# A change to a kernel

A Trainium2 kernel in Tile. Each change is traced through the code before it is run; then its result is given, and at the end why.

## The inputs

From the reference program:

~~~python
kernel_name = 'mk_perceiver_d1_seqx_r4_3a2d67'
~~~

The reference program's inputs, by name, type and shape:

~~~text
x: float32 [64, 64, 256]
ctx_1024: float32 [64, 256, 256]
L0_xattn_Wq: float32 [256, 256]
L0_xattn_bq: float32 [256]
L0_xattn_Wk: float32 [256, 256]
L0_xattn_bk: float32 [256]
L0_xattn_Wv: float32 [256, 256]
L0_xattn_bv: float32 [256]
L0_xattn_Wo: float32 [256, 256]
L0_xattn_bo: float32 [256]
L0_attn_w_qkv: float32 [256, 768]
L0_attn_b_qkv: float32 [768]
L0_attn_w_out: float32 [256, 256]
L0_attn_b_out: float32 [256]
L0_ffn_w_gate: float32 [1024, 256]
L0_ffn_w_up: float32 [1024, 256]
L0_ffn_w_down: float32 [256, 1024]
~~~

## The kernel

This version passes the check below. Lines that stand in the diff are not repeated here, as marked.

~~~python
from contextlib import ExitStack
import concourse.bass as bass
import concourse.tile as tile
from concourse import mybir
from concourse._compat import with_exitstack
F32 = mybir.dt.float32
BF16 = mybir.dt.bfloat16
AF = mybir.ActivationFunctionType
ALU = mybir.AluOpType
AX = mybir.AxisListType
PSUM = bass.MemoryType.PSUM
P = 128
D = 256
H = 16
E = D // H
KC = D // P
NJ = P // (2 * E)
B = 64
T = 64
S = 256
SC = S // P
G = 8
NG = B // G
NT = G * T
NI = NT // P
# ... lines 26 to 32 stand in the diff
def tile_perceiver(ctx: ExitStack, tc: tile.TileContext, a: dict, out: bass.AP):
    nc = tc.nc
    order = ctx.enter_context(ExitStack())
    const = ctx.enter_context(tc.tile_pool(name="const", bufs=1))
    io = ctx.enter_context(tc.tile_pool(name="io", bufs=3))
    act = ctx.enter_context(tc.tile_pool(name="act", bufs=2))
    att = ctx.enter_context(tc.tile_pool(name="att", bufs=2))
    small = ctx.enter_context(tc.tile_pool(name="small", bufs=4))
    ps_sc = ctx.enter_context(tc.tile_pool(name="ps_sc", bufs=1, space=PSUM))
    ps_mm = ctx.enter_context(tc.tile_pool(name="ps_mm", bufs=4, space=PSUM))
    def mm_tile(name, dtype=F32):
        return ps_mm.tile([P, 512 if dtype == F32 else 1024], dtype, tag="mm", name=name)
    def constant(name, dtype=F32, eng=None):
        src = a[name]
        t = const.tile(list(src.shape), dtype, name=name)
        (eng or nc.scalar).dma_start(t, src)
        return t
    def load_x(g):
        t = io.tile([P, NI, D], F32, tag="x", name=f"x_{g}", bufs=4)
        nc.sync.dma_start(t, a["x"][g])
        return t
    def load_ctx(bp):
        t = io.tile([P, KC, 2 * S], F32, tag="cT", name=f"cT_{bp}", bufs=2)
        nc.sync.dma_start(t, a["ctx"][bp])
        return t
    cTs = {0: load_ctx(0)}
    wT = {n: constant("w" + n, eng=nc.sync) for n in "kv"}
    bkc = constant("bk_c")
    xs = {0: load_x(0)}
    ident = constant("ident")
    wT["q"] = constant("wq", eng=nc.sync)
# ... lines 64 to 71 stand in the diff
    bvc, bv2c = constant("bv_c"), constant("bv2_c")
    brow = att.tile([P, 2, D], F32, tag="PT", name="brow")
    for i, name in enumerate(("bo_r", "bo2_r")):
        nc.scalar.dma_start(brow[:, i, :], a[name])
    xs[1] = load_x(1)
    wqkv = constant("wqkv", eng=nc.sync)
    wout = constant("wout", eng=nc.sync)
    ident16 = const.tile([P, P], BF16, name="ident16")
# ... lines 80 to 87 stand in the diff
    nc.gpsimd.memset(ones, 1.0)
    def query_bias(col, name):
        t = const.tile([P, KC, 2], F32, name=name)
        for hg in range(KC):
            nc.vector.tensor_scalar(t[:, hg, :], qpar, col[:, hg:hg + 1], None, ALU.mult)
        return t
    bqm, bqm2 = query_bias(bqc, "bqm"), query_bias(bqkc, "bqm2")
    def out_bias(w, vcol, brow, name):
        rep = att.tile([P, KC, P], F32, tag="PS", name=f"rep_{name}")
        nc.vector.tensor_copy(rep, vcol.unsqueeze(2).to_broadcast([P, KC, P]))
        pm = mm_tile(f"ob_{name}")
        for kc in range(KC):
            nc.tensor.matmul(pm[:, 0:D], rep[:, kc, :], w[:, kc, :], start=(kc == 0),
                             stop=(kc == KC - 1))
# ... lines 102 to 114 stand in the diff
        flat = raw.rearrange("p c d -> p (c d)")
        part = small.tile([P, 1], F32, tag="wpart", name=f"wpart_{name}")
        nc.vector.tensor_reduce(part, flat, AX.X, ALU.add, apply_absolute_value=True)
        total = mm_tile(f"wtotal_{name}")
        nc.tensor.matmul(total[:, 0:1], ones, part, start=True, stop=True)
        unit = const.tile([P, 1], F32, name=f"unit_{name}")
        nc.vector.tensor_scalar(unit, total[:, 0:1], 1.0 / (P * ni * no), EPS, ALU.mult, ALU.max)
        scale = small.tile([P, 1], F32, tag="wscale", name=f"wscale_{name}")
        nc.vector.reciprocal(scale, unit)
        nc.vector.tensor_scalar(flat, flat, scale, MAGIC, ALU.mult, ALU.add)
        nc.vector.tensor_scalar(flat, flat, MAGIC + 1.0, MAGIC - 1.0, ALU.min, ALU.max)
        t = const.tile([P, ni, no], BF16, name=f"wq_{name}")
        nc.gpsimd.tensor_scalar(t.rearrange("p c d -> p (c d)"), flat, MAGIC, None, ALU.subtract)
        return t, unit
    def ln_stats(src, name, mv, tiles):
        for i in tiles:
            st = small.tile([P, 6], F32, tag="st", name=f"st_{name}_{i}")
            nc.vector.bn_stats(st, src[:, i, :])
            nc.vector.bn_aggr(mv[:, i, :], st)
    def ln_rstd(mv, name):
        var = small.tile([P, NI], F32, tag="var", name=f"var_{name}")
        nc.gpsimd.tensor_scalar(var, mv[:, :, 1], EPS, None, ALU.add)
        y = small.tile([P, NI], F32, tag="rstd", name=f"rstd_{name}")
        nc.gpsimd.tensor_tensor(y, var, mhalf, ALU.pow)
        t = small.tile([P, NI], F32, tag="newton", name=f"newton_{name}")
        nc.gpsimd.tensor_tensor(t, y, y, ALU.mult)
# ... lines 141 to 155 stand in the diff
    def transposed(src, name, t, kc):
        pt = mm_tile(f"tp_{name}_{kc}")
        for i in range(NI):
            nc.tensor.transpose(pt[:, i * P:(i + 1) * P], src[:, i, kc * P:(kc + 1) * P], ident)
        nc.scalar.copy(t[:, kc, :], pt)
    def features(w, c0, src, name):
        pm = mm_tile(name)
        for kc in range(KC):
            nc.tensor.matmul(pm, w[:, kc, c0:c0 + P], src[:, kc, :], start=(kc == 0),
                             stop=(kc == KC - 1))
        return pm
    def queries(w, bias, xnT, name, qm, hg):
        pm = features(w, hg * P, xnT, f"q_{name}_{hg}")
        for h in range(2):
            nc.scalar.activation(qm[:, hg, :, h, :], pm.rearrange("p (b q) -> p b q", q=T),
                                 AF.Identity, bias=bias[:, hg, h:h + 1], scale=qpar[:, h:h + 1])
    def keys(w, c0, bias, src, name, kT, hg):
        pm = features(w, c0 + hg * P, src, f"k_{name}_{hg}")
        nc.scalar.activation(kT[:, hg, :], pm, AF.Identity, bias=bias)
    def values(w, c0, src, name, v, i0):
        pm = mm_tile(f"v_{name}_{i0}")
        for i in range(2):
            for kc in range(KC):
                nc.tensor.matmul(pm[:, i * D:(i + 1) * D],
                                 src[:, kc, (i0 + i) * P:(i0 + i + 1) * P],
                                 w[:, kc, c0:c0 + D], start=(kc == 0), stop=(kc == KC - 1))
        nc.scalar.copy(v[:, i0:i0 + 2, :], pm.rearrange("p (i d) -> p i d", d=D))
    def add_projected(w, yT, xg, name, i):
        pm = mm_tile(f"o_{name}_{i}")
        for kc in range(KC):
            nc.tensor.matmul(pm[:, 0:D], yT[:, kc, i * P:(i + 1) * P], w[:, kc, :], start=(kc == 0),
                             stop=(kc == KC - 1))
        later.append((0.5, lambda: nc.vector.tensor_tensor(xg[:, i, :], pm[:, 0:D], xg[:, i, :],
                                                           ALU.add)))
# ... lines 190 to 244 stand in the diff
        for hg in range(KC):
            for c in range(SC):
# ... lines 247 to 253 stand in the diff
                nc.tensor.matmul(av[2 * E * j:2 * E * (j + 1), D + hg * P:D + (hg + 1) * P],
                                 ones[:, 0:2 * E], pS[:, j, hg, :], start=True, stop=True)
        a4 = av.rearrange("p (c h q) -> p c h q", h=2, q=T)
        t = small.tile([P, 2 * KC, T], F32, tag="keep", name=f"keep_{n}", bufs=2)
        nc.scalar.activation(t, a4[:, :, 0, :], AF.Copy, scale=par[:, 0:1])
        later.append((1.4, lambda: cross_out(n, a4, t, yT)))
    def cross_out(n, a4, t, yT):
# ... lines 261 to 267 stand in the diff
        nm = f"s{g}"
        d, s, pTs = {}, {}, {}
        def add_cross(i):
            if not i:
                d["mv"] = moments(nm)
            add_projected(wT["o"], yTa, xg, f"a{g}", i)
            later_stats(xg, nm, d["mv"], (i,))
# ... lines 275 to 281 stand in the diff
            transposed(d["xn"], nm, d["xnT"], kc)
        def query(hg):
            if not hg:
                d["qm"] = act.tile([P, KC, G, 2, T], F32, tag="sqm", name=f"sqm_{g}", bufs=1)
            queries(wqkv, bqm2, d["xnT"], nm, d["qm"], hg)
        def key(hg):
            if not hg:
                d["kT"] = act.tile([P, KC, NT], F32, tag="skT", name=f"skT_{g}", bufs=1)
            keys(wqkv, D, bqkc[:, KC + hg:KC + hg + 1], d["xnT"], nm, d["kT"], hg)
        def value(i0):
            if not i0:
                d["v"] = act.tile([P, NI, D], F32, tag="sv", name=f"sv_{g}", bufs=1)
            values(wqkv, 2 * D, d["xnT"], nm, d["v"], i0)
        def scores(hg, j0):
            scs = [mm_tile(f"ssc_{g}_{hg}_{j0 + i}") for i in range(2)]
            for b in range(G):
                for h in range(2):
                    for i in range(2):
                        r = slice(2 * E * (j0 + i), 2 * E * (j0 + i + 1))
                        nc.tensor.matmul(scs[i][h * T:(h + 1) * T, b * T:(b + 1) * T],
                                         d["qm"][r, hg, b, h, :], d["kT"][r, hg, b * T:(b + 1) * T],
                                         start=True, stop=True)
            for i in range(2):
                later.append((1.4, lambda i=i: masked(hg, j0 + i, scs[i])))
        def masked(hg, j, sc):
            k = f"{nm}_{hg}_{j}"
            t = s[hg, j] = att.tile([P, G, T], F32, tag="s", name=f"s_{k}", bufs=4)
            nc.vector.tensor_tensor(t, sc.rearrange("p (b k) -> p b k", k=T),
                                    causal.unsqueeze(1).to_broadcast([P, G, T]), ALU.add)
            mx = small.tile([P, G], F32, tag="smax", name=f"smax_{k}")
            nc.vector.tensor_reduce(mx, t, AX.X, ALU.max)
            nc.gpsimd.tensor_tensor(t, t, mx.unsqueeze(2).to_broadcast([P, G, T]), ALU.subtract)
        def exps(hg, j0):
            for j in (j0, j0 + 1):
                nc.scalar.activation(s[hg, j], s[hg, j], AF.Exp)
        def normalise(hg, j0):
            for j in (j0, j0 + 1):
                later.append((0.85, lambda j=j: divided(hg, j)))
        def divided(hg, j):
            t = s[hg, j]
            tot = small.tile([P, G], F32, tag="stot", name=f"stot_{nm}_{hg}_{j}")
            nc.vector.reduce_sum(tot, t, axis=AX.X)
            nc.vector.reciprocal(tot, tot)
            nc.gpsimd.tensor_tensor(t, t, tot.unsqueeze(2).to_broadcast([P, G, T]), ALU.mult)
        def transpose(hg, j0):
            for j in (j0, j0 + 1):
                t = s.pop((hg, j))
                pt = mm_tile(f"stp_{g}_{hg}_{j}")
                for bp in range(G // 2):
                    nc.tensor.transpose(pt[:, bp * P:(bp + 1) * P],
                                        t[:, 2 * bp:2 * bp + 2, :].rearrange("p b k -> p (b k)"),
                                        ident)
                pT = pTs[hg, j] = att.tile([P, G // 2, P], F32, tag="spT", name=f"spT_{g}_{hg}_{j}",
                                           bufs=4)
                nc.scalar.copy(pT.rearrange("p b n -> p (b n)"), pt)
        def product(hg):
            if not hg:
                d["yT"] = act.tile([P, KC, NT], F32, tag="yT", name=f"yT_{nm}", bufs=3)
            av = [mm_tile(f"sav_{g}_{hg}_{bl}") for bl in range(2)]
            for bp in range(G // 2):
                for bl in range(2):
                    r = slice(bl * T, (bl + 1) * T)
                    for j in range(NJ):
                        d0 = hg * P + 2 * E * j
                        nc.tensor.matmul(av[bl][2 * E * j:2 * E * (j + 1), bp * P:(bp + 1) * P],
                                         d["v"][r, bp, d0:d0 + 2 * E], pTs[hg, j][r, bp, :], start=True,
                                         stop=True)
            for bl in range(2):
                a4 = av[bl].rearrange("p (bp h q) -> p bp h q", h=2, q=T)
                t = small.tile([P, G // 2, T], F32, tag="skeep", name=f"skeep_{g}_{hg}_{bl}", bufs=2)
                nc.scalar.activation(t, a4[:, :, 0, :], AF.Copy, scale=par[:, 0:1])
                later.append((0.5, lambda bl=bl, a4=a4, t=t: keep(hg, bl, a4, t)))
        def keep(hg, bl, a4, t):
            y4 = d["yT"][:, hg, :].rearrange("p (bp bl q) -> p bp bl q", bl=2, q=T)
            nc.vector.scalar_tensor_tensor(y4[:, :, bl, :], a4[:, :, 1, :], par[:, 1:2], t, ALU.mult,
                                           ALU.add)
        def add_self(i):
            if not i:
# ... lines 360 to 380 stand in the diff
        nc.vector.tensor_reduce(amax, src, AX.X, ALU.max, apply_absolute_value=True)
        nc.vector.tensor_scalar(amax, amax, EPS, None, ALU.max)
        scale = small.tile([P, k], F32, tag=f"qscale{k}", name=f"qscale_{name}")
        nc.vector.reciprocal(scale, amax)
        nc.vector.tensor_scalar(scale, scale, 127.0, None, ALU.mult)
        unit = small.tile([P, k], F32, tag=f"qunit{k}", name=f"qunit_{name}")
        nc.vector.tensor_scalar(unit, amax, 1.0 / 127.0, None, ALU.mult)
        return scale, unit
    def ffn(g, xg):
# ... lines 390 to 411 stand in the diff
                for kc in range(KC):
                    o = (i * KC + kc) * P
                    nc.tensor.transpose(pt[:, o:o + P], d["q"][:, i, kc * P:(kc + 1) * P], ident16)
            qT = d["qT"] = act.tile([P, NI, KC, P], BF16, tag="qT", name=f"qT_{nm}", bufs=1)
            nc.scalar.copy(qT.rearrange("p i k n -> p (i k n)"), pt)
        def gate_up(i, n0):
            gate, up = mm_tile(f"gate_{nm}_{i}_{n0}"), mm_tile(f"up_{nm}_{i}_{n0}")
            for w, pm in ((wg, gate), (wu, up)):
                for kc in range(KC):
                    nc.tensor.matmul(pm, d["qT"][:, i, kc, :], w[:, kc, n0:n0 + 512],
# ... lines 422 to 442 stand in the diff
                nc.tensor.transpose(pt[:, k * P:(k + 1) * P], hqs[i][:, k * P:(k + 1) * P], ident16)
            t = hqs[i] = act.tile([P, FC, P], BF16, tag="hqT", name=f"hqT_{nm}_{i}")
            nc.scalar.copy(t.rearrange("p k n -> p (k n)"), pt)
        def down(i):
            pm = mm_tile(f"down_{nm}_{i}")
            for k in range(FC):
                nc.tensor.matmul(pm[:, 0:D], hqs[i][:, k, :], wd[:, k, :], start=(k == 0),
                                 stop=(k == FC - 1))
            later.append((0.5, lambda: nc.vector.scalar_tensor_tensor(
                xg[:, i, :], pm[:, 0:D], units[i], xg[:, i, :], ALU.mult, ALU.add)))
        def first_half(i):
            if i >= 2 and i - 2 < NI:
                round_hidden(i - 2)
            if i < NI:
                gate_up(i, 0)
            if i >= 3:
                down(i - 3)
        def second_half(i):
            if i < NI:
                gate_up(i, 512)
            if 0 < i <= NI:
                later.append((2.1, lambda: scale_hidden(i - 1)))
            if i >= 2:
# ... lines 466 to 478 stand in the diff
    ready = [0, 0]
    place = [0]
    later = []
    owner = [None]
    def flush(us=1e9):
        while later and us > 0:
            t, f = later.pop(0)
            us -= t
            f()
    def run(k):
        if any(o == k for o in owner[1:]):
            flush()
            del owner[1:]
        _, _, f = streams[k].pop(0)
        had = len(later)
        f()
        if len(later) > had:
# ... lines 496 to 512 stand in the diff
            run(k)
            flush()
    def begin(k, steps):
        if not streams[k]:
            ready[k] = place[0]
        streams[k] += steps
        count[k] = len(steps)
    mvs = {}
    qms, kTs, vs, yTs = {}, {}, {}, {}
    def prepare(g):
        nm = f"a{g}"
        mv = moments(nm)
        for i0 in range(0, NI, 2):
            later_stats(xs[g], nm, mv, (i0, i0 + 1))
# ... lines 527 to 533 stand in the diff
            transposed(xn, nm, xnT, kc)
        qms[g] = act.tile([P, KC, G, 2, T], F32, tag="qm", name=f"qm_{g}")
        yTs[g] = act.tile([P, KC, NT], F32, tag="yT", name=f"yT_a{g}", bufs=3)
        yield
        for hg in range(KC):
            queries(wT["q"], bqm, xnT, nm, qms[g], hg)
            if g:
                add_bias(xs[g], bo_r, 2 * hg)
            yield
    def project(bp, half):
        if half == 0:
            kTs[bp] = att.tile([P, KC, 2 * S], F32, tag="kT", name=f"kT_{bp}")
        if half < 2:
            keys(wT["k"], 0, bkc[:, half:half + 1], cTs[bp], f"a{bp}", kTs[bp], half)
        if half == 2:
            vs[bp] = att.tile([P, 2 * SC, D], F32, tag="v", name=f"v_{bp}")
        if half >= 2:
            values(wT["v"], 0, cTs[bp], f"a{bp}", vs[bp], 2 * (half - 2))
        if half == 3 and bp + 2 < B // 2:
            cTs[bp + 2] = load_ctx(bp + 2)
    order.enter_context(tc.manual_schedule(engines={
        mybir.EngineType.PE, mybir.EngineType.Activation, mybir.EngineType.DVE,
        mybir.EngineType.Pool}))
    first = prepare(0)
    for _ in range(3):
        next(first)
        flush()
    for half in range(4):
# ... lines 562 to 598 stand in the diff
                    run(1)
            if g:
                xs[g + 1] = load_x(g + 1)
            ahead = prepare(g + 1)
        if n == 0:
            bo2_r = out_bias(wout, bv2c, brow[:, 1, :], "bo_r2")
        elif n == 1:
            for i0 in range(0, NI, 2):
                add_bias(xs[0], bo_r, i0)
        elif n == 2:
            wg, g_unit = load_quantised("gate", KC, FF, nc.sync)
        elif n == 4:
# ... lines 611 to 627 stand in the diff
    def tiles(w):
        return w.reshape(w.shape[0] // P, P, w.shape[1]).transpose(1, 0, 2)
    def column(v):
        return v.reshape(-1, P).T
    def row(v):
        return np.broadcast_to(v, (P, v.shape[0]))
# ... lines 634 to 641 stand in the diff
        "ctx": f("ctx_1024").reshape(B // 2, 2 * S, KC, P).transpose(0, 3, 2, 1),
# ... lines 643 to 650 stand in the diff
        "bqk_c": column(bqkv[:2 * D]), "bv2_c": column(bqkv[2 * D:]),
        "bo2_r": row(f("L0_attn_b_out")),
        "wqkv": tiles(f("L0_attn_w_qkv")), "wout": tiles(f("L0_attn_w_out")),
        "wgate": tiles(f("L0_ffn_w_gate").T), "wup": tiles(f("L0_ffn_w_up").T),
        "wdown": tiles(f("L0_ffn_w_down").T),
    }
    for n in "qkvo":
        r["w" + n] = tiles(f("L0_xattn_W" + n).T)
    return {k: np.ascontiguousarray(v) for k, v in r.items()}
def kernel(**inputs):
    import concourse.bacc as _bacc
    import concourse.tile as _tile
    from concourse import mybir as _mybir
    from concourse.bass_utils import run_bass_kernel_spmd as _run
    nc = _bacc.Bacc("TRN2", target_bir_lowering=False, num_devices=1)
    arrays, args = {}, {}
    for name, arr in _layouts(inputs).items():
        arrays[f"in_{name}_dram"] = arr
        args[name] = nc.dram_tensor(f"in_{name}_dram", arr.shape, _mybir.dt.from_np(arr.dtype),
                                    kind="ExternalInput").ap()
    out = nc.dram_tensor("out_0_dram", (NG, P, NI, D), F32, kind="ExternalOutput").ap()
    with _tile.TileContext(nc) as tc:
        tile_perceiver(tc, args, out)
    r = _run(nc, [arrays], core_ids=[0])
    got = r.results[0]["out_0_dram"].reshape(NG, P, NI, D)
    return got.transpose(0, 2, 1, 3).reshape(B, T, D)
~~~

## The check

Each version is built for the chip and then run in the instruction-level simulator with its race detector on. The run must end, and the outputs must be finite and agree with the reference within bounds. A version can fail by a data race, a semaphore race, a deadlock, NaN or inf, wrong values, a read of memory that it has not written, or a refusal by the build. The simulator fills memory that was never written with NaN and refuses most reads of bytes that still belong to an earlier tile. Tile gives a tile its slot at its first write; tiles of one tag take their slots in the order in which the code first writes them, while other ready work may be reordered; a deadlock over slots is found when the kernel is built. The race detector takes semaphore waits and drains, with what follows from them, as order. Queue order serves between TensorE's matmuls and transposes, except in the row-tile case below; on another engine it does not order a compute instruction's write after an earlier compute instruction's read, whatever the distance. It also counts as data races, when nothing orders them, two engines on one PSUM bank and 32-partition quadrant, reads included; two matmuls from different row tiles of one tiling mode into one bank and quadrant; and two Pool instructions in which different Q7 cores both read or both write the same 16 partitions, the cores being counted from each operand's start partition. A wait on an engine's compute instruction covers its earlier compute instructions. Most reads of SBUF or PSUM bytes last written under another tensor's name are refused, padding included.

## Change 1, to the kernel above

~~~diff
--- before.py
+++ after.py
@@ -26,7 +26,6 @@
 FF = 1024
 FC = FF // P
 MAGIC = 12582912.0
-NQ = 2 * T // 32
 NEG = -3.0e38
 EPS = 1e-5
 @with_exitstack
@@ -64,8 +63,8 @@
     par = constant("par")
     qpar = constant("qpar")
     bqc, bqkc = constant("bq_c"), constant("bqk_c")
-    mask = constant("mask")
-    term = constant("term")
+    bqc, bqkc = constant("bq_c"), constant("bqk_c")
+    sel = constant("sel", BF16)
     cTs[1] = load_ctx(1)
     wT["o"] = constant("wo", eng=nc.sync)
     causal = constant("causal")
@@ -80,8 +79,6 @@
     nc.vector.tensor_copy(ident16, ident)
     magic = const.tile([P, 1], F32, name="magic")
     nc.gpsimd.memset(magic, MAGIC)
-    unmagic = const.tile([P, 1], F32, name="unmagic")
-    nc.gpsimd.memset(unmagic, -MAGIC)
     mhalf = const.tile([P, NI], F32, name="mhalf")
     nc.gpsimd.memset(mhalf, -0.5)
     ones = const.tile([P, P], F32, name="ones")
@@ -102,13 +99,11 @@
         t = const.tile([P, D], F32, name=name)
         nc.vector.tensor_tensor(t, pm[:, 0:D], brow, ALU.add)
         return t
-    ones16 = const.tile([P, P], BF16, name="ones16")
-    nc.gpsimd.memset(ones16, 1.0)
-    m3s = []
+    msl = []
     for i in range(2):
-        t = const.tile([P, NJ, 4, KC * NQ], F32, name=f"m3_{i}")
+        t = const.tile([P, NJ, 32], BF16, name=f"msl_{i}")
         nc.gpsimd.memset(t, 0.0)
-        m3s.append(t)
+        msl.append(t)
     def load_quantised(name, ni, no, eng):
         raw = att.tile([P, ni, no], F32, tag="PT", name=f"wffn_{name}")
         eng.dma_start(raw, a["w" + name])
@@ -141,15 +136,12 @@
         nc.gpsimd.tensor_tensor(t, t, var, ALU.mult)
         nc.gpsimd.tensor_scalar(t, t, -0.5, 1.5, ALU.mult, ALU.add)
         nc.gpsimd.tensor_tensor(y, y, t, ALU.mult)
-        b = small.tile([P, NI], F32, tag="shift", name=f"shift_{name}")
-        nc.gpsimd.tensor_tensor(b, y, mv[:, :, 0], ALU.mult)
-        nc.gpsimd.tensor_scalar(b, b, -1.0, None, ALU.mult)
-        return y, b
-    def ln_apply(src, y, b, name):
-        xn = act.tile([P, NI, D], F32, tag="xn", name=f"xn_{name}")
+        return y
+    def ln_apply(src, mv, y, name):
+        xn = act.tile([P, NI, D], F32, tag="xn", name=f"xn_{name}", bufs=2)
         for i in range(NI):
-            nc.scalar.activation(xn[:, i, :], src[:, i, :], AF.Identity, bias=b[:, i:i + 1],
-                                 scale=y[:, i:i + 1])
+            nc.vector.tensor_scalar(xn[:, i, :], src[:, i, :], mv[:, i, 0:1], y[:, i:i + 1],
+                                    ALU.subtract, ALU.mult)
         return xn
     def moments(name):
         return small.tile([P, NI, 2], F32, tag="mv", name=f"mv_{name}")
@@ -190,55 +182,53 @@
     def add_bias(xg, bias, i0):
         nc.gpsimd.tensor_tensor(xg[:, i0:i0 + 2, :], xg[:, i0:i0 + 2, :],
                                 bias.unsqueeze(1).to_broadcast([P, 2, D]), ALU.add)
-    def scores(n, qm, kT):
-        sc = ps_sc.tile([P, NJ, SC, KC, P], F32, tag="sc", name=f"sc_{n}")
+    def scores_max(n, qm, kT):
+        sc = ps_sc.tile([P, NJ, 512], F32, tag="sc", name=f"sc_{n}")
         b, k0 = n % G, (n % 2) * S
         for hg in range(KC):
+            for j in range(NJ):
+                r = slice(2 * E * j, 2 * E * (j + 1))
+                nc.tensor.matmul(sc[:, j, hg * S:(hg + 1) * S],
+                                 qm[r, hg, b, :, :].rearrange("p h q -> p (h q)"),
+                                 kT[r, hg, k0:k0 + S], start=True, stop=True)
+        nm = small.tile([P, NJ, KC], F32, tag="nm", name=f"nm_{n}")
+        nc.vector.tensor_reduce(nm, sc.rearrange("p j (c s) -> p j c s", s=S), AX.X, ALU.max,
+                                negate=True)
+        ms = msl[n % 2]
+        nc.vector.tensor_copy(ms[:, :, 0:KC], nm)
+        nc.vector.tensor_tensor(nm, nm, ms[:, :, 0:KC], ALU.subtract)
+        nc.vector.tensor_copy(ms[:, :, KC:2 * KC], nm)
+        nc.vector.tensor_tensor(ms[:, :, 2 * KC:3 * KC], nm, ms[:, :, KC:2 * KC], ALU.subtract)
+        return ms
+    def max_rows(n, ms):
+        pt = mm_tile(f"mtp_{n}", BF16)
+        nc.tensor.transpose(pt[:, 0:P], ms.rearrange("p j s -> p (j s)"), ident16)
+        mT = small.tile([P, P], BF16, tag="mT", name=f"mT_{n}", bufs=2)
+        nc.scalar.copy(mT, pt[:, 0:P])
+        return mT
+    def probabilities(n, qm, kT, mT):
+        b, k0 = n % G, (n % 2) * S
+        sc = ps_sc.tile([P, NJ, 512], F32, tag="sc", name=f"scT_{n}")
+        for hg in range(KC):
+            for j in range(NJ):
+                r = slice(2 * E * j, 2 * E * (j + 1))
+                nc.tensor.matmul(sc[:, j, hg * S:(hg + 1) * S], sel[r, hg, :],
+                                 mT[r, :].unsqueeze(1).to_broadcast([2 * E, SC, P]),
+                                 start=True, stop=False, skip_group_check=True)
             for c in range(SC):
                 for j in range(NJ):
                     r = slice(2 * E * j, 2 * E * (j + 1))
-                    nc.tensor.matmul(sc[:, j, c, hg, :], kT[r, hg, k0 + c * P:k0 + (c + 1) * P],
+                    o = hg * S + c * P
+                    nc.tensor.matmul(sc[:, j, o:o + P], kT[r, hg, k0 + c * P:k0 + (c + 1) * P],
                                      qm[r, hg, b, :, :].rearrange("p h q -> p (h q)"),
-                                     start=not (hg or c), stop=False, skip_group_check=True)
-        tm = small.tile([P, NJ, SC, KC * NQ], F32, tag="tm", name=f"tm_{n}", bufs=2)
-        nc.vector.tensor_reduce(tm.rearrange("p j c m -> p (j c m)"),
-                                sc.rearrange("p j c g (b i) -> p (j c g b) i", i=32), AX.X, ALU.max,
-                                apply_transpose=True)
-        m3 = m3s[n % 2]
-        nc.vector.tensor_tensor(m3[:, :, 0:3, :],
-                                tm[:, :, 0:1, :].to_broadcast([P, NJ, 3, KC * NQ]),
-                                tm[:, :, 1:2, :].to_broadcast([P, NJ, 3, KC * NQ]), ALU.max)
-        return sc, m3
-    def max_rows(n, m3):
-        pt = mm_tile(f"mtp_{n}")
-        nc.tensor.transpose(pt[:, 0:P], m3.rearrange("p j t m -> p (j t m)"), ident)
-        x = small.tile([P, 32], F32, tag="mx", name=f"mx_{n}", bufs=2)
-        for k in range(2):
-            t = small.tile([P, 32], BF16, tag="mt", name=f"mt_{n}_{k}")
-            if not k:
-                for o in (x, t):
-                    nc.vector.tensor_reduce(o, pt[:, 0:P].rearrange("p (r i) -> p i r", i=32), AX.X,
-                                            ALU.max, negate=True)
-            else:
-                nc.vector.tensor_copy(t, x)
-            nc.vector.scalar_tensor_tensor(x, t, term[:, k:k + 1], x, ALU.mult, ALU.add)
-        mr = small.tile([P, KC * NQ, 32], BF16, tag="mr", name=f"mr_{n}", bufs=2)
-        nc.vector.tensor_tensor(mr, x.unsqueeze(1).to_broadcast([P, KC * NQ, 32]),
-                                mask.unsqueeze(2).to_broadcast([P, KC * NQ, 32]), ALU.mult)
-        return mr
-    def probabilities(n, sc, mr):
-        for j in range(NJ):
-            r = slice(2 * E * j, 2 * E * (j + 1))
-            nc.tensor.matmul(sc[:, j].rearrange("p c g q -> p (c g q)"), ones16[r, :],
-                             mr[r].rearrange("p m i -> p (m i)").unsqueeze(1)
-                             .to_broadcast([2 * E, SC, KC * P]),
-                             start=False, stop=True, skip_group_check=True)
-        pT = att.tile([P, NJ, SC, KC, P], F32, tag="PT", name=f"PT_{n}")
+                                     start=False, stop=True, skip_group_check=True)
+        pT = att.tile([P, NJ, KC, SC, P], F32, tag="PT", name=f"PT_{n}")
         pS = att.tile([P, NJ, KC, P], F32, tag="PS", name=f"PS_{n}")
         for j in range(0, NJ, 2):
-            nc.scalar.activation(pT[:, j:j + 2].rearrange("p j c g q -> p j (c g q)"),
-                                 sc[:, j:j + 2].rearrange("p j c g q -> p j (c g q)"), AF.Exp)
-            nc.gpsimd.tensor_tensor(pS[:, j:j + 2], pT[:, j:j + 2, 0], pT[:, j:j + 2, 1], ALU.add)
+            nc.scalar.activation(pT[:, j:j + 2].rearrange("p j c k n -> p j (c k n)"), sc[:, j:j + 2, :],
+                                 AF.Exp)
+            nc.gpsimd.tensor_tensor(pS[:, j:j + 2], pT[:, j:j + 2, :, 0, :], pT[:, j:j + 2, :, 1, :],
+                                    ALU.add)
         return pT, pS
     def cross_av(n, pT, pS, v, yT):
         av = mm_tile(f"av_{n}")
@@ -247,7 +237,7 @@
                 for j in range(NJ):
                     d0 = hg * P + 2 * E * j
                     nc.tensor.matmul(av[2 * E * j:2 * E * (j + 1), hg * P:(hg + 1) * P],
-                                     v[:, (n % 2) * SC + c, d0:d0 + 2 * E], pT[:, j, c, hg, :],
+                                     v[:, (n % 2) * SC + c, d0:d0 + 2 * E], pT[:, j, hg, c, :],
                                      start=(c == 0), stop=(c == SC - 1))
         for hg in range(KC):
             for j in range(NJ):
@@ -261,7 +251,7 @@
         nc.vector.scalar_tensor_tensor(t, a4[:, :, 1, :], par[:, 1:2], t, ALU.mult, ALU.add)
         nc.vector.reciprocal(t[:, KC:, :], t[:, KC:, :])
         b = n % G
-        nc.gpsimd.tensor_tensor(yT[:, :, b * T:(b + 1) * T], t[:, 0:KC, :], t[:, KC:, :], ALU.mult)
+        nc.vector.tensor_tensor(yT[:, :, b * T:(b + 1) * T], t[:, 0:KC, :], t[:, KC:, :], ALU.mult)
     def later_stats(src, name, mv, tiles):
         later.append((0.6 * len(tiles), lambda: ln_stats(src, name, mv, tiles)))
     def self_attention(g, xg, yTa):
@@ -275,7 +265,7 @@
         def root():
             d["y"] = ln_rstd(d["mv"], nm)
         def norm():
-            d["xn"] = ln_apply(xg, *d["y"], nm)
+            d["xn"] = ln_apply(xg, d["mv"], d["y"], nm)
         def turn(kc):
             if not kc:
                 d["xnT"] = act.tile([P, KC, NT], F32, tag="xnT", name=f"xnT_{nm}")
@@ -360,21 +350,21 @@
                 mvs[g] = moments(f"f{g}")
             add_projected(wout, d["yT"], xg, nm, i)
             later_stats(xg, f"f{g}", mvs[g], (i,))
-        def step(kind, lag, *calls):
-            return kind, lag, lambda: [f(*k) for f, *k in calls]
+        def step(pe, lag, *calls):
+            return pe, lag, lambda: [f(*k) for f, *k in calls]
         return [
-            *(step("H", 1, (add_cross, i)) for i in range(NI)), step("Z", 1, (root,)),
-            step("Z", 2, (norm,)), step("L", 1, (turn, 0)), step("L", 1, (turn, 1)),
-            step("L", 1, (query, 0)),
-            step("L", 1, (key, 0)), step("L", 1, (query, 1)), step("L", 1, (key, 1)),
-            step("H", 1, (scores, 0, 0)), step("L", 1, (value, 0)), step("H", 1, (scores, 0, 2)),
-            step("L", 1, (value, 2), (exps, 0, 0)), step("Z", 1, (normalise, 0, 0), (exps, 0, 2)),
-            step("L", 2, (transpose, 0, 0), (normalise, 0, 2)), step("H", 1, (scores, 1, 0)),
-            step("L", 1, (transpose, 0, 2)), step("H", 1, (scores, 1, 2)),
-            step("H", 1, (product, 0), (exps, 1, 0)), step("Z", 1, (normalise, 1, 0), (exps, 1, 2)),
-            step("L", 2, (transpose, 1, 0), (normalise, 1, 2)), step("Z", 1, (add_bias, xg, bo2_r, 0)),
-            step("L", 1, (transpose, 1, 2)), step("H", 1, (product, 1), (add_bias, xg, bo2_r, 2)),
-            *(step("H", 1, (add_self, i)) for i in range(NI))]
+            *(step(True, 1, (add_cross, i)) for i in range(NI)), step(False, 1, (root,)),
+            step(False, 2, (norm,)), step(True, 1, (turn, 0)), step(True, 1, (turn, 1)),
+            step(True, 1, (query, 0)),
+            step(True, 1, (key, 0)), step(True, 1, (query, 1)), step(True, 1, (key, 1)),
+            step(True, 1, (scores, 0, 0)), step(True, 1, (value, 0)), step(True, 1, (scores, 0, 2)),
+            step(True, 1, (value, 2), (exps, 0, 0)), step(False, 1, (normalise, 0, 0), (exps, 0, 2)),
+            step(True, 2, (transpose, 0, 0), (normalise, 0, 2)), step(True, 1, (scores, 1, 0)),
+            step(True, 1, (transpose, 0, 2)), step(True, 1, (scores, 1, 2)),
+            step(True, 1, (product, 0), (exps, 1, 0)), step(False, 1, (normalise, 1, 0), (exps, 1, 2)),
+            step(True, 2, (transpose, 1, 0), (normalise, 1, 2)), step(False, 1, (add_bias, xg, bo2_r, 0)),
+            step(True, 1, (transpose, 1, 2)), step(True, 1, (product, 1), (add_bias, xg, bo2_r, 2)),
+            *(step(True, 1, (add_self, i)) for i in range(NI))]
     def row_scale(src, name):
         k = src.shape[1]
         amax = small.tile([P, k], F32, tag=f"amax{k}", name=f"amax_{name}")
@@ -390,22 +380,23 @@
         nm = f"f{g}"
         d, h, hqs, units, scs = {}, {}, {}, {}, {}
         def root():
-            d["y"] = ln_rstd(mvs.pop(g), nm)
+            d["mv"] = mvs.pop(g)
+            d["y"] = ln_rstd(d["mv"], nm)
         def norm():
-            d["xn"] = ln_apply(xg, *d["y"], nm)
+            d["xn"] = ln_apply(xg, d["mv"], d["y"], nm)
         def row_scales():
             later.append((2.3, scale_rows))
         def scale_rows():
             scale, unit = row_scale(d["xn"], f"x{g}")
             u = d["u"] = small.tile([P, 2, NI], F32, tag="units", name=f"units_{g}", bufs=2)
-            nc.vector.tensor_scalar(u[:, 0, :], unit, g_unit, 0.5, ALU.mult, ALU.mult)
+            nc.vector.tensor_scalar(u[:, 0, :], unit, g_unit, None, ALU.mult)
             nc.vector.tensor_scalar(u[:, 1, :], unit, u_unit, None, ALU.mult)
             for i in range(NI):
                 nc.vector.tensor_scalar(d["xn"][:, i, :], d["xn"][:, i, :], scale[:, i:i + 1], MAGIC,
                                         ALU.mult, ALU.add)
         def round_rows():
             d["q"] = act.tile([P, NI, D], BF16, tag="q", name=f"q_{nm}", bufs=1)
-            nc.scalar.activation(d["q"], d["xn"], AF.Identity, bias=unmagic)
+            nc.vector.tensor_scalar(d["q"], d["xn"], MAGIC, 127.0, ALU.subtract, ALU.min)
         def turn_rows():
             pt = mm_tile(f"qtp_{nm}", BF16)
             for i in range(NI):
@@ -422,21 +413,19 @@
                                      start=(kc == 0), stop=(kc == KC - 1))
             if not n0:
                 h[i] = act.tile([P, 1, FF], F32, tag="h", name=f"h_{nm}_{i}")
-            a = h[i][:, 0, n0:n0 + 512]
-            t, u = (act.tile([P, 512], F32, tag=k, name=f"{k}_{nm}_{i}_{n0}") for k in ("tanh", "up"))
-            nc.scalar.activation(t, gate, AF.Tanh, scale=d["u"][:, 0, i:i + 1])
-            nc.scalar.activation(a, gate, AF.Copy, scale=d["u"][:, 0, i:i + 1])
-            nc.scalar.activation(u, up, AF.Copy, scale=d["u"][:, 1, i:i + 1])
-            nc.gpsimd.tensor_tensor(a, a, u, ALU.mult)
-            nc.gpsimd.tensor_tensor(t, t, a, ALU.mult)
-            nc.gpsimd.tensor_tensor(a, a, t, ALU.add)
+            sl = act.tile([P, 512], F32, tag="silu", name=f"silu_{nm}_{i}_{n0}")
+            nc.scalar.activation(sl, gate, AF.Silu, scale=d["u"][:, 0, i:i + 1])
+            later.append((0.75, lambda: nc.vector.scalar_tensor_tensor(
+                h[i][:, 0, n0:n0 + 512], up, d["u"][:, 1, i:i + 1], sl, ALU.mult, ALU.mult)))
         def scale_hidden(i):
             scs[i], units[i] = row_scale(h[i], f"h{nm}_{i}")
             nc.vector.tensor_tensor(units[i], units[i], d_unit, ALU.mult)
         def round_hidden(i):
             nc.scalar.activation(h[i], h[i], AF.Identity, scale=scs[i], bias=magic)
+            later.append((0.8, lambda: subtract(i)))
+        def subtract(i):
             hq = hqs[i] = act.tile([P, FF], BF16, tag="hq", name=f"hq_{nm}_{i}", bufs=1)
-            nc.scalar.activation(hq, h[i][:, 0, :], AF.Identity, bias=unmagic)
+            nc.vector.tensor_scalar(hq, h[i][:, 0, :], MAGIC, 127.0, ALU.subtract, ALU.min)
         def turn_hidden(i):
             pt = mm_tile(f"hqtp_{nm}_{i}", BF16)
             for k in range(FC):
@@ -466,13 +455,13 @@
                 turn_hidden(i - 2)
         def store():
             nc.gpsimd.dma_start(out[g], xg)
-        steps = [("Z", 1, root), ("Z", 2, norm), ("Z", 1, row_scales), ("Z", 2, round_rows),
-                 ("L", 1, turn_rows)]
+        steps = [(False, 1, root), (False, 2, norm), (False, 1, row_scales), (False, 2, round_rows),
+                 (True, 1, turn_rows)]
         for i in range(NI + 3):
-            steps.append(("H" if i >= 3 else "L", 1, lambda i=i: first_half(i)))
+            steps.append((True, 1, lambda i=i: first_half(i)))
             if i < NI + 2:
-                steps.append(("L", 1, lambda i=i: second_half(i)))
-        return steps + [("Z", 1, store)]
+                steps.append((True, 1, lambda i=i: second_half(i)))
+        return steps + [(False, 1, store)]
     LEFT = 4
     streams = [[], []]
     count = [1, 1]
@@ -496,17 +485,16 @@
             owner.append(k)
         if streams[k]:
             ready[k] = place[0] + streams[k][0][1]
-    def fill(kind):
+    def fill():
         place[0] += 1
         able = [k for k in range(2) if len(streams[k]) > LEFT * k and ready[k] <= place[0]]
         for k in list(able):
-            if streams[k][0][0] == "Z":
+            if not streams[k][0][0]:
                 run(k)
-                if not streams[k] or ready[k] > place[0] or streams[k][0][0] == "Z":
+                if not streams[k] or ready[k] > place[0] or not streams[k][0][0]:
                     able.remove(k)
         if able:
-            run(max(able, key=lambda k: (streams[k][0][0] == kind,
-                                         len(streams[k]) / count[k] - 0.4 * k)))
+            run(max(able, key=lambda k: len(streams[k]) / count[k] - 0.4 * k))
     def finish(k):
         flush()
         while streams[k]:
@@ -527,7 +515,7 @@
         yield
         y = ln_rstd(mv, nm)
         yield
-        xn = ln_apply(xs[g], *y, nm)
+        xn = ln_apply(xs[g], mv, y, nm)
         yield
         xnT = act.tile([P, KC, NT], F32, tag="xnT", name=f"xnT_{nm}")
         for kc in range(KC):
@@ -562,37 +550,37 @@
         project(0, half)
     for _ in first:
         pass
-    sc, m3 = scores(0, qms[0], kTs[0])
+    ms = scores_max(0, qms[0], kTs[0])
     bo_r = out_bias(wT["o"], bvc, brow[:, 0, :], "bo_r1")
     ahead = iter(())
-    done = None
     for n in range(B):
         g, b, bp = n // G, n % G, n // 2
-        if done is not None:
-            cross_av(n - 1, *done, vs[(n - 1) // 2], yTs[(n - 1) // G])
-        if bp + 1 < B // 2:
-            project(bp + 1, 2 * (n % 2))
-        flush(1.5)
-        fill("L")
-        mr = max_rows(n, m3)
+        mT = max_rows(n, ms)
         flush()
         if b == 0 and g:
             finish(0)
             begin(0, self_attention(g - 1, xs[g - 1], yTs[g - 1]))
             if g > 1:
                 begin(1, ffn(g - 2, xs[g - 2]))
-        for _ in range(2):
-            fill("H")
-            flush()
-        done = probabilities(n, sc, mr)
+        fill()
+        if b == 2:
+            next(ahead, None)
+        flush()
+        pT, pS = probabilities(n, qms[g], kTs[bp], mT)
+        fill()
+        flush()
+        if bp + 1 < B // 2:
+            project(bp + 1, 2 * (n % 2))
+        fill()
+        flush()
+        if n + 1 < B:
+            ms = scores_max(n + 1, qms[(n + 1) // G], kTs[(n + 1) // 2])
+        cross_av(n, pT, pS, vs[bp], yTs[g])
+        next(ahead, None)
+        fill()
         if bp + 1 < B // 2:
             project(bp + 1, 2 * (n % 2) + 1)
-        next(ahead, None)
-        fill("H")
-        flush()
-        fill("L")
-        if n + 1 < B:
-            sc, m3 = scores(n + 1, qms[(n + 1) // G], kTs[(n + 1) // 2])
+        fill()
         if b == 1 and g + 1 < NG:
             if g > 2:
                 while len(streams[1]) > count[1]:
@@ -611,17 +599,17 @@
             wu, u_unit = load_quantised("up", KC, FF, nc.sync)
         elif n == 6:
             wd, d_unit = load_quantised("down", FC, D, nc.sync)
-    cross_av(B - 1, *done, vs[B // 2 - 1], yTs[NG - 1])
     finish(0)
     begin(0, self_attention(NG - 1, xs[NG - 1], yTs[NG - 1]))
     begin(1, ffn(NG - 2, xs[NG - 2]))
     while streams[0]:
-        fill("L")
+        fill()
         flush()
     begin(1, ffn(NG - 1, xs[NG - 1]))
     finish(1)
     order.close()
 def _layouts(inputs):
+    import ml_dtypes
     import numpy as np
     def f(name):
         return np.asarray(inputs[name], dtype=np.float32)
@@ -634,8 +622,8 @@
     bqkv = f("L0_attn_b_qkv")
     first = (np.arange(P) // E) % 2 == 0
     par = np.stack([first, ~first], 1).astype(np.float32)
-    own, t = np.arange(P) % (KC * NQ), np.arange(P) % 32 // (KC * NQ)
-    mask = (own[:, None] == np.arange(KC * NQ)) & (t[:, None] < 3)
+    slot = np.arange(P) % 32
+    sel = np.stack([(slot < 3 * KC) & (slot % KC == hg) for hg in range(KC)], 1)
     q = np.arange(P) % T
     r = {
         "x": f("x").reshape(NG, NI, P, D).transpose(0, 2, 1, 3),
@@ -643,8 +631,7 @@
         "ident": np.eye(P, dtype=np.float32),
         "par": par,
         "qpar": par * E ** -0.5,
-        "mask": mask.astype(np.float32),
-        "term": -np.stack([t >= 1, t >= 2], 1).astype(np.float32),
+        "sel": np.broadcast_to(sel[:, :, None], (P, KC, P)).astype(ml_dtypes.bfloat16),
         "causal": np.where(np.arange(T)[None, :] <= q[:, None], 0.0, NEG).astype(np.float32),
         "bq_c": column(f("L0_xattn_bq")), "bk_c": column(f("L0_xattn_bk")),
         "bv_c": column(f("L0_xattn_bv")), "bo_r": row(f("L0_xattn_bo")),
~~~

### Trace

1. Hunks in order.
- Constants: NQ goes. The `mask` and `term` loads become a second `bqc, bqkc = constant("bq_c"), constant("bqk_c")` and `sel` (BF16, [128,2,128]).
- `unmagic`, `ones16` and `m3s` go; `msl` comes, two BF16 [128,4,32] tiles.
- `ln_rstd` returns only y; `ln_apply` moves to DVE and reads `mv`.
- `scores` becomes `scores_max`. `probabilities` recomputes scores into a second tile of tag "sc" (4 banks, bufs=1).
- PT layout becomes [P,NJ,KC,SC,P], and `cross_av` follows it. The last product of `cross_out` moves from Pool to DVE.
- Steps carry a bool instead of H/L/Z. FFN uses Silu, and the subtractions of MAGIC move to DVE.
- Main loop order changes, with five `fill()` calls per n. Host layouts swap mask/term for `sel`.

2. Duplicate constants. Could the second "bq_c" in the bufs=1 pool wait for ever? All constants come through one variable `t` and live together in the passing kernel, so slots there go by `name`. The second "bq_c" then takes the first one's slot. The first tile's only accessor is its load DMA, because both Python names are rebound on the next line before any use. Its release therefore needs only that DMA, and the second load waits for it. Both loads carry the same data, and later readers hold the second tile. If the builder refuses a repeated name, the build stops; no printed line shows such a refusal, so this stays a residual doubt.

3. Names. Are `sel`, `par`, `qpar`, `bqc`, `bqkc` and `causal` all loaded? Yes. A search for `mask`, `term`, `m3s`, `ones16`, `unmagic` and NQ in the printed new lines finds no user left. `sel` is made with `.astype(ml_dtypes.bfloat16)`, `ml_dtypes` is imported in `_layouts`, and the tile is BF16, so the DMA on the scalar queue does not cast.

4. `scores_max`, n=0. For hg=0,1 and j=0..3: row tile j (partitions 32j to 32j+31) writes `sc[:, j, hg*256:(hg+1)*256]`, which is bank j. Do different row tiles meet in one bank? No: bank j takes only row tile j. The start at hg=1 clears bits of the whole bank, but hg=0 is one finished matmul and its data stays. The reduce reads [P,4,2,256] and gives `nm` [P,4,2], which is −max. The one PSUM input on DVE is legal.

5. Split. `ms[:, :, 0:2]` is the bf16 head, `nm` becomes the remainder, 2:4 the second term, 4:6 the third. Columns 6..31 come from the memset of the whole tile, so the transpose reads nothing unwritten. For n=2 the writes reuse msl[0], last read by the transpose of n=0; the tile tracking orders that.

6. `max_rows`: bf16 in, `ident16`, bf16 PSUM out, 128 even contiguous columns, so the pairing rule for 2-byte transposes is met. Row 32j+s of mT holds slot s for the 128 (h,q) columns. `sel` row p is one where s<6 and s%2==hg: slots 0,2,4 for hg=0 and 1,3,5 for hg=1. These match the layout of step 5, and the sum is −max for head group hg.

7. Accumulation in `probabilities`. Could a start wipe a live sum? Order for hg=0: the four `start=True` matmuls over columns 0:256 of banks 0..3, then c=0 and c=1 with `start=False`. Only then hg=1 starts on 256:512. The PSUM page of the Trainium skill says `first_mm` clears bits over the whole bank, not data. At hg=1's start the hg=0 columns need no further add, and at hg=0's adds the bits are set. The kT matmuls on 0:128 and 128:256 land on columns just written. The `to_broadcast([2 * E, SC, P])` gives 256 moving columns, equal to the output.

8. Layout. Column hg*256+c*128+q of bank j equals pT[j,hg,c,q], as the exp's rearrange says. pS adds c=0 and c=1, and `cross_av` reads `pT[:, j, hg, c, :]`. All agree. In `av` the start at hg=1,c=0 in quadrant j follows both c steps of hg=0.

9. The "sc" slot. Sequence: sc_0, scT_0, sc_1, scT_1. sc_1 waits for the exps of n=0, which need only PE work already issued. scT_1 waits for the reduce of sc_1. No cycle.

10. Three `ln_apply` users share "xn" with two slots, now written on DVE. Could three live at once? Take group g≥3, five fills per n. Places 1–4: add_cross; 5: root; 7: norm of self; 8 and 9: the turns, ending xn_s. Stream 1 runs its four leftovers at 5–8, root at 9, norm at 11, row_scales at 12, round_rows at 14, ending xn_f. `prepare` gets stats and rstd at n=2, then xn at n=3 after three fills (place 18) and its transposes at n=4. The lifetimes do not stack to three.

11. `mv` now lives until norm. Four slots in tag "mv": per group s(g−1), a(g+1), f(g−1). The fourth write after f(g−1) is s(g+1), in group g+2, while f(g−1) is read in group g+1. Closed by that order. `next(ahead)` runs 2 times at n=2 and once at n=3..7; `prepare` needs six, done at n=6.

12. mm slots with deferred readers. After `cross_av` the main loop has no flush until the next n: av is held, self `scores` may hold two, a key takes the fourth, then `gate` of the other stream needs one of the four slots to come free. av's reader `cross_out` is first in `later` and is issued at the next flush. Does that DVE work depend on the blocked PE? It needs av, `keep` from ACT (issued before the Silu), and earlier DVE reduces on finished matmuls. The first `masked` is next in `later`; its "s" slot was released by transposes earlier on PE. So PE waits and resumes. Same-stream steps flush first through `owner`; the tail of `run` is partly left out.

13. FFN order. first_half(i): `round_hidden(i-2)` defers `subtract`, then `gate_up(i,0)` defers the write of h[i]. With two "h" slots, h[2] replaces h[0]; `subtract(0)` stands ahead of that write in FIFO, so the slot is free. `hq` has one slot: subtract(1) in first_half(3) follows turn_hidden(0) in second_half(2). `scale_hidden(0)` is deferred in second_half(1) and flushed before round_hidden(0). The "silu" tag has two slots, and each mult is flushed between halves.

14. Values. The dropped 0.5 and the tanh form together become Silu(gate·u0)·(up·u1); `g_unit` with op1 absent is legal. Each deferred multiply reads one PSUM input (`up`) and one SBUF input. Rounding subtracts MAGIC exactly and clips at 127. Silu is a listed function of ScalarE in the Trainium skill.

15. Last trips. n=63: no `scores_max` or project, `cross_av(63)` defers cross_out, and `finish(0)` starts with a flush before self-attention 7 reads yTs[7]. Space: the `tanh` and `up` tags (8 KiB) become one `silu` tag of 4 KiB, so growth is none.

16. Weighing. Nothing was followed to a failure. The riskiest new access is the accumulation of kT·q onto the `sel` product with a whole-bank start at hg=1, closed by the hg-outer loop around both inner loops. The residual doubts are the repeated constant names and a slot cycle in "mm". The forecast is a pass.

Verdict before the run: it passes the check (chance of passing: 72 in 100).

### Result

The version passed the check.

## Why change 1 passed

A near version read memory that it had not written, or went out of bounds:

~~~text
RuntimeError: Attempt to read data for sbuf tensor qm_1_859 (id: 115) accessed memory that's uninitialized
~~~

From that version to this one:

~~~diff
--- before.py
+++ after.py
@@ -564,4 +564,6 @@
                 begin(1, ffn(g - 2, xs[g - 2]))
         fill()
+        if b == 2:
+            next(ahead, None)
         flush()
         pT, pS = probabilities(n, qms[g], kTs[bp], mT)
~~~

The riskiest place is the look-ahead. `prepare` needs six `next` calls: stats, rstd, `ln_apply`, transposes, then `queries` for hg=0 and for hg=1. `ahead = prepare(g + 1)` is made at the end of b=1.

The passing kernel called `next(ahead, None)` once per n before `scores(n + 1, ...)`, so b=2 to b=7 gave six. The change puts `scores_max(n + 1, qms[(n + 1) // G], ...)` ahead of that call. At b=7 only the calls of b=2 to b=6 come first: five.

The added `if b == 2: next(ahead, None)` restores the sixth. With it the calls are two at b=2 and four at b=3 to b=6, so the hg=1 queries are issued at n=6, before n=7 reads `qms[1]`.

The near version lacks exactly those two lines. At n=7, `scores_max(8, qms[1], ...)` reads `qm[r, hg, b, :, :]` while the hg=1 half is unwritten, and the message names `qm_1`. That the failing read is the hg=1 one is likely; the message does not print the instruction.

The rule comes from the code's order and the message: Tile orders a read after writes already issued, so a writer issued later protects nothing. The pass settles nothing about the chip, which was not run.

The trace in hindsight. The deciding step is 11, as a side count: "2 times at n=2 and once at n=3..7; `prepare` needs six, done at n=6". The recount agrees: 2 + 4 = 6. It did not name the reader that makes n=6 the deadline, `scores_max(8, ...)` at n=7, and step 16 ranked another access as the riskiest.

Step 12 makes one false remark. Step 2 guessed that slots in the constant pool go by `name`; the pass settles that the repeated names build. Step 12 says that the tail of `run` is partly left out, which is false: the diff prints it, `owner.append(k)` and then the update of `ready[k]`; the pass shows no deadlock over "mm" slots.

To carry over. When a consumer is moved ahead of a generator's `next` call inside a loop iteration, count the calls issued before the first consuming trip against the yields the producer needs; losing one call leaves the last part of the tile unwritten.
